# A change to a kernel

A Trainium2 kernel in raw Bass. Each change is traced through the code before it is run; then its result is given, and at the end why.

## The inputs

From the reference program:

~~~python
kernel_name = 'mk_adaln_d2_jaxref_r8_8b3d2b'
~~~

The reference program's inputs, by name, type and shape:

~~~text
L0_attn_x: float32 [8, 512, 128]
L0_attn_w_norm: float32 [128]
L0_attn_W_in: float32 [128, 96]
L0_attn_b_in: float32 [96]
L0_attn_W_x: float32 [32, 32]
L0_attn_b_x: float32 [32]
L0_attn_W_dt: float32 [32, 32]
L0_attn_b_dt: float32 [32]
L0_attn_W_out: float32 [32, 128]
L0_attn_b_out: float32 [128]
L0_ffn_W_r: float32 [128, 128]
L0_ffn_W_k: float32 [128, 128]
L0_ffn_W_v: float32 [128, 128]
L0_ffn_mu_r: float32 [128]
L0_ffn_mu_k: float32 [128]
L0_c: float32 [8, 128]
L0_wmod: float32 [128, 768]
L1_attn_Wq: float32 [128, 128]
L1_attn_Wk: float32 [128, 128]
L1_attn_Wv: float32 [128, 128]
L1_attn_Wo: float32 [128, 128]
L1_attn_bo: float32 [128]
L1_attn_denom_bias: float32 [1, 16, 1, 1]
L1_ffn_W_r: float32 [128, 128]
L1_ffn_W_k: float32 [128, 128]
L1_ffn_W_v: float32 [128, 128]
L1_ffn_mu_r: float32 [128]
L1_ffn_mu_k: float32 [128]
L1_c: float32 [8, 128]
L1_wmod: float32 [128, 768]
~~~

## The kernel

This version passes the check below. Parts that the changes do not touch are left out, as marked.

~~~python
from contextlib import ExitStack
import concourse.bass as bass
from concourse import mybir
ALU = mybir.AluOpType
ACT = mybir.ActivationFunctionType
AX_X = mybir.AxisListType.X
F32 = mybir.dt.float32
BF16 = mybir.dt.bfloat16
NB = 8
L = 512
D = 128
P = 128
NT = L // P
S = 32
H = 16
HD = D // H
HG = 4
NG = H // HG
NU = 10
HALF = 64
PARTS = 3
NS = PARTS * (PARTS + 1) // 2
KA = NS * HD
KB = KA + PARTS
NEG = -1.0e30
LOWEST = -3.0e38
LN_EPS = 1e-5
RMS_EPS = 1e-8
LOADS = 2 * (PARTS + 1)
READS = (1, 2, 3, 4, 6, 8, 10, 12, 14, 16)
NR = READS[-1]
WEIGH = ((0, 0, 256), (0, 256, 512), (1, 128, 320), (1, 320, 512), (2, 256, 512), (3, 384, 512))
PERIOD = NG * NU
DEPTH = 5
T_LOAD = 0
T_LN0 = 3
T_STD0 = 5
T_HAT0 = 6
T_H = 8
T_SQ = 11
T_SUM = 13
T_RMS = 14
T_XH = 16
T_HN = 17
T_GATE0 = 18
T_UZG = 19
T_UDT = 22
T_SCAN = 24
T_X1 = 27
T_LN1 = 28
T_STD1 = 30
T_HAT1 = 32
T_HC0 = 34
T_DIFF0 = 35
T_MIX0 = 37
T_R0 = 38
T_K0 = 40
T_KV0 = 42
T_X2 = 43
T_LN2 = 45
T_STD2 = 47
T_HAT2 = 48
T_HC1 = 50
T_Q = 52
T_K = 54
T_REST_Q = 54
T_REST_K = 59
T_PART2_Q = 56
T_PART2_K = 60
T_PART3_Q = 60
T_PART3_K = 61
T_V = 60
T_STORE = 62
T_STACK = 66
T_GATE1 = 67
T_ROW = 72
T_MAX = T_ROW + NU
T_COL = T_ROW + 2 * NU
T_PV = T_COL + NU + 1
T_TURN = T_PV + len(WEIGH)
T_LOAD_GB = T_TURN + NU * (NG - 1)
T_OC = T_TURN + NU * (NG - 1) + 4
T_X3 = T_OC + 2
T_LN3 = T_X3 + 1
T_STD3 = T_X3 + 3
T_GATE2 = T_X3 + 4
T_HAT3 = T_X3 + 5
T_HC2 = T_X3 + 7
T_DIFF1 = T_X3 + 8
T_MIX1 = T_X3 + 10
T_R1 = T_X3 + 12
T_K1 = T_X3 + 15
T_KV1 = T_X3 + 18
T_OUT = T_X3 + 20
assert T_OUT < PERIOD * DEPTH
def build(nc, x, w_in, w_norm, b_in, w_x, b_x, w_dt, b_dt, w_out, b_out, f0, c0T, wmod0,
          wqT, wkT, wvT, woT, bo, denom_bias, f1, c1T, wmod1, out):
    ctx = ExitStack()
    with ctx:
        def sb(name, shape, dt=F32):
            return ctx.enter_context(nc.sbuf_tensor(name, shape, dt))
        def bank(name):
            return ctx.enter_context(nc.psum_tensor(name, [P, 512], F32))
        mod_dram = nc.dram_tensor("mod_rows", (NB, 6 * D), F32).ap()
        q_dram = nc.dram_tensor("q_parts", (2, PARTS, HD, H, L), BF16).ap()
        k_dram = nc.dram_tensor("k_parts", (2, NS, HD, H, L), BF16).ap()
# ... lines 107 to 122 left out
        mod_row = sb("mod_row", [NB, 6, D])
        wq_sb = sb("wq_sb", [P, D])
        wk_sb = sb("wk_sb", [P, D])
        wv_sb = sb("wv_sb", [P, D])
        wo_sb = sb("wo_sb", [P, D])
# ... lines 128 to 132 left out
        gb1 = sb("gb1", [P, D])
        x_in = sb("x_in", [P, 2, NT, D])
        stats = [sb(f"stats{n}", [P, NT, 6]) for n in range(4)]
        mean_var = [sb(f"mean_var{n}", [P, NT, 2]) for n in range(4)]
        var_eps = [sb(f"var_eps{n}", [P, NT]) for n in range(4)]
        rstd = [sb(f"rstd{n}", [P, NT]) for n in range(4)]
        x_hat = [sb(f"x_hat{n}", [P, NT, D]) for n in range(4)]
        h_tok = sb("h_tok", [P, NT, D])
        h_sq = sb("h_sq", [P, NT, D])
        h_sum = sb("h_sum", [P, NT])
        h_mean = sb("h_mean", [P, NT])
        h_rms = sb("h_rms", [P, NT])
        h_norm = h_sq
        x_plus_h = x_hat[0]
        hn_ch = sb("hn_ch", [P, L])
        w_out_g = sb("w_out_g", [S + 1, D])
        g_tanh = sb("g_tanh", [S, L])
        uz = sb("uz", [2 * S, L])
        u_tanh = sb("u_tanh", [S, L])
        dt_tanh = sb("dt_tanh", [S, L])
        keep = sb("keep", [S, L])
        feed = sb("feed", [S, L])
        state = sb("state", [S, L])
        y = sb("y", [S + 1, L])
        gate_raw, gate_sign, gate_abs, gate_size = (t[0:NB, :].rearrange("b (k c) -> b k c", k=4)
                                                    for t in (keep, feed, state, u_tanh))
        x1 = sb("x1", [P, NT, D])
        x2 = sb("x2", [P, NT, D])
        x_bo = sb("x_bo", [P, 2, NT, D])
# ... lines 162 to 166 left out
        wv_g1 = sb("wv_g1", [P, D])
        h_ch = [sb(f"h_ch{n}", [P, 1 + L]) for n in range(3)]
        h_diff = [x_hat[1][:, :, :].rearrange("p t c -> p (t c)"), x_hat[3][:, :, :].rearrange("p t c -> p (t c)")]
        mix_k = h_diff
        ffn_out = [sb(f"ffn_out{n}", [P, NT, D]) for n in range(2)]
        mix_r = [t[:, :, :].rearrange("p t c -> p (t c)") for t in ffn_out]
        r_tanh = [sb(f"r_tanh{n}", [P, L]) for n in range(2)]
        k_sq = [sb(f"k_sq{n}", [P, L]) for n in range(2)]
        qk_full = sb("qk_full", [P, 2, L])
        qk_rest = sb("qk_rest", [P, 2, L])
        qk_part = sb("qk_part", [P, 2, PARTS, L], BF16)
# ... lines 178 to 188 left out
        o_tok = sb("o_tok", [P, NT, D])
# ... lines 190 to 193 left out
        front = bank("front")
        end = bank("end")
# ... lines 196 to 212 left out
        hc2_ps hc2_done diff1_done mix1_done r1_ps r1_done k1_ps k1_done ksq1_done kv1_ps kv1_done
        x4_done out_stored waited""".split()
        s = {name: ctx.enter_context(nc.semaphore(name)) for name in names}
        def floor0(count):
            return max(count, 0) if isinstance(count, int) else count
        def stand_alone(eng, count):
            if not isinstance(count, int):
                eng.sem_inc(s["waited"], 1)
        def over(t):
            return t.unsqueeze(1).broadcast_to([t.shape[0], NT, t.shape[1]])
        def along(t):
            return t.unsqueeze(2).broadcast_to([P, NT, D])
        def tiles(t):
            return t.rearrange("p (t c) -> p t c", t=NT)
        def group_at(T, start):
            if 0 <= T - start < PERIOD:
                return (T - start) // NU, (T - start) % NU
            return None, None
        def iterations(eng, stage):
            def body(i, parity):
                for slot in range(PERIOD):
                    for n in range(DEPTH):
                        b = i + 1 - n
                        if not isinstance(b, int) or 0 <= b < NB:
                            stage(b, (parity + 1 - n) % 2, PERIOD * n + slot)
# ... lines 238 to 248 left out
        def _(sp):
            def load(dst, src, name):
                sp.dma_start(dst, src).then_inc(s[name], 16)
            def col(v, lo, hi):
                return v[lo:hi].rearrange("(p o) -> p o", o=1)
            def load_x(b, q):
                load(x_in[:, q], x[bass.ds(b, 1)].rearrange("o (t p) c -> p (o t) c", p=P), "x_loaded")
            sp.sem_inc(s["out_stored"], 16)
# ... lines 257 to 270 left out
            load(w_out_sb[S:S + 1, :], b_out.rearrange("(o n) -> o n", o=1), "w_loaded")
            for dst, src in ((wq_sb, wqT), (wk_sb, wkT), (wv_sb, wvT), (wo_sb, woT)):
                load(dst[:, :], src, "w_loaded")
            load(bo_sb[:, :], bo.partition_broadcast(P), "w_loaded")
            load(exp_bias[:, :], denom_bias.rearrange("a h b c -> (a h b c)").partition_broadcast(P), "w_loaded")
            for n, f in enumerate((f0, f1)):
                for j in range(3):
                    load(ffn_w[:, n, j], f[j], "w_loaded")
                for j in range(2):
                    load(ffn_mu[:, n, j:j + 1], col(f[3 + j], 0, D), "w_loaded")
            sp.wait_ge(s["modrow_done"], 1)
            load(mod_dram.rearrange("b (k c) -> b k c", k=6), mod_row[:, :, :], "mod_stored")
            sp.wait_ge(s["mod_stored"], 16)
            sp.wait_ge(s["pool_const"], 7)
            def stage(b, q, T):
                if T == T_LOAD:
                    if not isinstance(b, int) or b > 0:
                        sp.wait_ge(s["xh_done"], floor0(b - 1))
                        stand_alone(sp, b)
                        sp.wait_ge(s["x_loaded"], 16 * b)
                        stand_alone(sp, b)
                        load_x(b, q)
                        sp.wait_ge(s["mod_loaded"], 16 * b)
                        stand_alone(sp, b)
                    sp.wait_ge(s["wog1_done"], floor0(b - 1))
                    stand_alone(sp, b)
                    row = mod_dram[bass.ds(b, 1), 0:5 * D].rearrange("o n -> (o n)").partition_broadcast(P)
                    load(mod[:, q].rearrange("p k c -> p (k c)"), row, "mod_loaded")
                if T == T_LOAD_GB:
                    sp.wait_ge(s["wg1_done"], b)
                    stand_alone(sp, b)
                    row = mod_dram[bass.ds(b, 1), 5 * D:].rearrange("o n -> (o n)").partition_broadcast(P)
                    load(gb1[:, :], row, "gb1_loaded")
                if T == T_STORE:
                    sp.wait_ge(s["part1_done"], 2 * (b + 1))
                    stand_alone(sp, b)
                    sp.wait_ge(s["part2_done"], 2 * (b + 1))
                    stand_alone(sp, b)
                    sp.wait_ge(s["part3_done"], 2 * (b + 1))
                    stand_alone(sp, b)
                    load(q_dram[q].rearrange("j d h l -> (d h) j l"), qk_part[:, 0], "parts_stored")
                    slot = 0
                    for part in range(PARTS):
# ... lines 314 to 316 left out
                        slot += n
                if T == T_STACK:
                    sp.wait_ge(s["parts_stored"], 16 * (1 + PARTS) * (b + 1))
                    stand_alone(sp, b)
                    sp.wait_ge(s["stacks_loaded"], 16 * LOADS * b)
                    stand_alone(sp, b)
                    sp.wait_ge(s["col_ready"], floor0(NU * NG * (b - 1)))
                    stand_alone(sp, b)
                    for half in range(2):
# ... lines 326 to 328 left out
                        for n in range(PARTS, 0, -1):
                            load(q_stack[row:row + HD * n, q],
                                 q_dram[q, 0:n].rearrange("j d (t s) l -> s (j d) t l", s=2)[half],
                                 "stacks_loaded")
                            row += HD * n
                g, k = group_at(T, T_MAX)
                if k == 3:
                    G = NG * b + g
# ... lines 337 to 345 left out
                if T == T_OUT:
                    sp.wait_ge(s["x4_done"], b + 1)
                    stand_alone(sp, b)
                    dst = out[bass.ds(b, 1)].rearrange("o (t p) c -> p (o t) c", p=P)
                    load(dst, x4[:, :, :], "out_stored")
            iterations(sp, stage)
            sp.wait_ge(s["out_stored"], 16 * (NB + 1))
        @block.gpsimd
        def _(pool):
# ... lines 355 to 371 left out
            def inv_std(n, b):
                pool.wait_ge(s[f"ln{n}_mv"], NT * (b + 1))
                stand_alone(pool, b)
                nc.gpsimd.tensor_scalar(var_eps[n][:, :], mean_var[n][:, :, 1], LN_EPS, None,
                                        ALU.add).then_inc(s[f"ln{n}_rs"], 1)
                pool.wait_ge(s[f"ln{n}_rs"], 2 * b + 1)
                stand_alone(pool, b)
                nc.gpsimd.tensor_tensor(rstd[n][:, :], var_eps[n][:, :], neg_half[:, :],
                                        ALU.pow).then_inc(s[f"ln{n}_rs"], 1)
            def diff(n, b):
                pool.wait_ge(s[f"hc{2 * n}_done"], b + 1)
                stand_alone(pool, b)
                nc.gpsimd.tensor_tensor(h_diff[n], h_ch[2 * n][:, 1:1 + L], h_ch[2 * n][:, 0:L],
                                        ALU.subtract).then_inc(s[f"diff{n}_done"], 1)
            def rest(n, b):
                pool.wait_ge(s["part1_done"], 2 * b + n + 1)
                stand_alone(pool, b)
                nc.gpsimd.tensor_tensor(qk_rest[:, n], qk_full[:, n], qk_part[:, n, 0],
                                        ALU.subtract).then_inc(s["rest_done"], 1)
            def last_part(n, b):
                pool.wait_ge(s["part2_done"], 2 * b + n + 1)
                stand_alone(pool, b)
                nc.gpsimd.tensor_tensor(qk_part[:, n, 2], qk_rest[:, n], qk_part[:, n, 1],
                                        ALU.subtract).then_inc(s["part3_done"], 1)
# ... lines 396 to 414 left out
            def stage(b, q, T):
# ... lines 416 to 421 left out
                if T == T_H:
# ... lines 423 to 425 left out
                    stand_alone(pool, b)
                    nc.gpsimd.tensor_tensor(x_hat[0][:, :, :], x_hat[0][:, :, :], over(mod[:, q, 1]),
                                            ALU.mult).then_inc(s["h_scaled"], 1)
                    pool.wait_ge(s["h_scaled"], b + 1)
                    stand_alone(pool, b)
                    nc.gpsimd.tensor_tensor(h_tok[:, :, :], x_hat[0][:, :, :], over(mod[:, q, 0]),
                                            ALU.add).then_inc(s["h_done"], 1)
                elif T == T_RMS:
                    pool.wait_ge(s["h_sum_done"], b + 1)
                    stand_alone(pool, b)
                    nc.gpsimd.tensor_scalar(h_mean[:, :], h_sum[:, :], 1.0 / D, RMS_EPS, ALU.mult,
                                            ALU.add).then_inc(s["rms_step"], 1)
                    pool.wait_ge(s["rms_step"], 2 * b + 1)
                    stand_alone(pool, b)
                    nc.gpsimd.tensor_tensor(h_rms[:, :], h_mean[:, :], neg_half[:, :],
                                            ALU.pow).then_inc(s["rms_step"], 1)
                    pool.wait_ge(s["rms_step"], 2 * b + 2)
                    stand_alone(pool, b)
                    nc.gpsimd.tensor_tensor(h_norm[:, :, :], h_tok[:, :, :], along(h_rms[:, :]),
                                            ALU.mult).then_inc(s["hn_done"], 1)
                elif T == T_XH:
                    nc.gpsimd.tensor_tensor(x_hat[0][:, :, :], h_tok[:, :, :], over(mod[:, q, 2]),
                                            ALU.mult).then_inc(s["gh_done"], 1)
                    pool.wait_ge(s["gh_done"], b + 1)
                    stand_alone(pool, b)
                    nc.gpsimd.tensor_tensor(x_plus_h[:, :, :], x_hat[0][:, :, :], x_in[:, q],
                                            ALU.add).then_inc(s["xh_done"], 1)
                elif T == T_GATE0:
                    nc.gpsimd.tensor_tensor(w_out_g[:, :], w_out_sb[:, :], mod[0:S + 1, q, 2],
                                            ALU.mult).then_inc(s["wog_done"], 1)
                    nc.gpsimd.tensor_tensor(wv_g0[:, :], ffn_w[:, 0, 2], mod[:, q, 3],
                                            ALU.mult).then_inc(s["wg0_done"], 1)
                elif T == T_DIFF0:
                    diff(0, b)
                elif T == T_X2:
                    pool.wait_ge(s["kv0_done"], b + 1)
                    stand_alone(pool, b)
                    nc.gpsimd.tensor_tensor(x2[:, :, :], x1[:, :, :], ffn_out[0][:, :, :],
                                            ALU.add).then_inc(s["x2_done"], 1)
                if T == T_REST_Q:
                    rest(0, b)
                if T == T_REST_K:
                    rest(1, b)
                if T == T_PART3_Q:
                    last_part(0, b)
                if T == T_PART3_K:
                    last_part(1, b)
                if T == T_GATE1:
                    pool.wait_ge(s["x3_done"], floor0(b - 1))
                    stand_alone(pool, b)
                    pool.wait_ge(s["x2_done"], b + 1)
                    stand_alone(pool, b)
                    nc.gpsimd.tensor_tensor(g_bo[:, :], bo_sb[:, :], mod[:, q, 4],
                                            ALU.mult).then_inc(s["gbo_done"], 1)
                    pool.wait_ge(s["gbo_done"], b + 1)
                    stand_alone(pool, b)
                    nc.gpsimd.tensor_tensor(x_bo[:, q], x2[:, :, :], over(g_bo[:, :]),
                                            ALU.add).then_inc(s["xbo_done"], 1)
                    nc.gpsimd.tensor_tensor(wo_g[:, q], wo_sb[:, :], mod[:, q, 4],
                                            ALU.mult).then_inc(s["wog1_done"], 1)
                elif T == T_GATE2:
                    pool.wait_ge(s["kv1_ps"], b)
                    stand_alone(pool, b)
                    pool.wait_ge(s["gb1_loaded"], 16 * (b + 1))
                    stand_alone(pool, b)
                    nc.gpsimd.tensor_tensor(wv_g1[:, :], ffn_w[:, 1, 2], gb1[:, :],
                                            ALU.mult).then_inc(s["wg1_done"], 1)
                elif T == T_DIFF1:
                    diff(1, b)
                elif T == T_OUT:
                    pool.wait_ge(s["kv1_done"], b + 1)
                    stand_alone(pool, b)
                    pool.wait_ge(s["out_stored"], 16 * (b + 1))
                    stand_alone(pool, b)
                    nc.gpsimd.tensor_tensor(x4[:, :, :], x3[:, :, :], ffn_out[1][:, :, :],
                                            ALU.add).then_inc(s["x4_done"], 1)
            iterations(pool, stage)
        @block.scalar
        def _(act):
            act.wait_ge(s["w_loaded"], 16 * N_WEIGHTS)
            nc.scalar.activation(c_tanh[:, :, :], c_sb[:, :, :], ACT.Tanh, scale=0.5).then_inc(s["c_tanh_done"], 1)
            nc.scalar.activation(exp_bias[:, :], exp_bias[:, :], ACT.Exp).then_inc(s["bias_exp"], 1)
            act.wait_ge(s["vec_const"], 1)
            act.wait_ge(s["mod_ready"], 1)
            def to_channels(n, b, src):
                act.wait_ge(s[f"hc{n}_ps"], b + 1)
                nc.scalar.activation(h_ch[n][:, 1:1 + L], src[:, :], ACT.Identity,
                                     scale=mod_col[:, n, bass.ds(b, 1)],
                                     bias=mod_col[:, n + 3, bass.ds(b, 1)]).then_inc(s[f"hc{n}_done"], 1)
            def ffn_r(n, b, src):
                act.wait_ge(s[f"r{n}_ps"], b + 1)
                nc.scalar.activation(r_tanh[n][:, :], src[:, :], ACT.Tanh, scale=0.5)\
                    .then_inc(s[f"r{n}_done"], 1)
            def ffn_k(n, b, src):
                act.wait_ge(s[f"k{n}_ps"], b + 1)
                nc.scalar.activation(k_sq[n][:, :], src[:, :], ACT.Relu).then_inc(s[f"k{n}_done"], 1)
                act.wait_ge(s[f"k{n}_done"], b + 1)
                nc.scalar.activation(k_sq[n][:, :], k_sq[n][:, :], ACT.Square).then_inc(s[f"ksq{n}_done"], 1)
            def first_part(n, b):
                act.wait_ge(s[("q_full", "k_full")[n]], b + 1)
                nc.scalar.activation(qk_part[:, n, 0], qk_full[:, n], ACT.Copy).then_inc(s["part1_done"], 1)
            def second_part(n, b):
                act.wait_ge(s["rest_done"], 2 * b + n + 1)
                nc.scalar.activation(qk_part[:, n, 1], qk_rest[:, n], ACT.Copy).then_inc(s["part2_done"], 1)
            def stage(b, q, T):
                g, k = group_at(T, T_COL)
                if k is not None:
                    G = NG * b + g
                    if k == 0:
                        act.wait_ge(s["pv_done"], floor0(G - 1))
                    act.wait_ge(s["col_ready"], NU * G + k + 1)
                    nc.scalar.activation(probs[:, g % 2, k], col_bank[k % 2][:, :], ACT.Exp)\
                        .then_inc(s["exp_done"], 1)
                if T == T_SQ:
                    act.wait_ge(s["h_done"], b + 1)
                    nc.scalar.activation(h_sq[:, :, :], h_tok[:, :, :], ACT.Square).then_inc(s["h_sq_done"], 1)
                elif T == T_HN:
                    act.wait_ge(s["hn_ps"], b + 1)
                    nc.scalar.activation(hn_ch[:, :], front[:, :], ACT.Copy).then_inc(s["hn_copied"], 1)
                elif T == T_UZG:
                    act.wait_ge(s["uzg_ps"], b + 1)
                    nc.scalar.activation(uz[:, :], front[0:2 * S, :], ACT.Identity, bias=b_uzg[0:2 * S, :])\
                        .then_inc(s["uz_done"], 1)
                    nc.scalar.activation(g_tanh[:, :], front[2 * S:3 * S, :], ACT.Tanh, scale=0.5,
                                         bias=b_uzg[2 * S:3 * S, :]).then_inc(s["g_done"], 1)
                elif T == T_UDT:
                    act.wait_ge(s["udt_ps"], b + 1)
                    nc.scalar.activation(dt_tanh[:, :], front[S:2 * S, :], ACT.Tanh, scale=0.5,
                                         bias=b_xdt[S:2 * S, :]).then_inc(s["dt_done"], 1)
                    nc.scalar.activation(u_tanh[:, :], front[0:S, :], ACT.Tanh, bias=b_xdt[0:S, :])\
                        .then_inc(s["ut_done"], 1)
                elif T == T_HC0:
                    to_channels(0, b, front)
                elif T == T_R0:
                    ffn_r(0, b, front)
                elif T == T_K0:
                    ffn_k(0, b, front)
                elif T == T_HC1:
                    to_channels(1, b, end)
                elif T == T_Q:
                    act.wait_ge(s["q_ps"], b + 1)
                    nc.scalar.activation(qk_full[:, 0], end[:, :], ACT.Copy, scale=HD ** -0.5)\
                        .then_inc(s["q_full"], 1)
                    first_part(0, b)
                elif T == T_K:
                    act.wait_ge(s["k_ps"], b + 1)
                    nc.scalar.activation(qk_full[:, 1], end[:, :], ACT.Copy).then_inc(s["k_full"], 1)
                    first_part(1, b)
                elif T == T_V:
                    act.wait_ge(s["pv_done"], floor0(NG * (b - 1)))
                    act.wait_ge(s["v_ps"], b + 1)
                    nc.scalar.activation(v_aug[:, q, :, :, 0:HD],
                                         end[:, :].rearrange("p (t h d) -> p t h d", t=NT, h=H),
                                         ACT.Copy).then_inc(s["v_done"], 1)
                elif T == T_OC:
                    act.wait_ge(s["oc_ps"], b + 1)
                    nc.scalar.activation(o_ch[:, :], end[:, :], ACT.Copy).then_inc(s["oc_done"], 1)
                elif T == T_HC2:
                    to_channels(2, b, end)
                elif T == T_R1:
                    ffn_r(1, b, end)
                elif T == T_K1:
                    ffn_k(1, b, end)
                if T == T_PART2_Q:
                    second_part(0, b)
                if T == T_PART2_K:
                    second_part(1, b)
                g, k = group_at(T, T_MAX)
                if k == 3:
                    G = NG * b + g
                    act.wait_ge(s["max_loaded"], floor0(16 * HG * (G - 1)))
                    act.wait_ge(s["max_ps"], G + 1)
                    nc.scalar.activation(max_rows[:, g % 2], turn_b[0:HG * PARTS * NT, 0:P],
                                         ACT.Copy).then_inc(s["max_copied"], 1)
                g, k = group_at(T, T_TURN)
                if k == 0:
                    G = NG * b + g
                    act.wait_ge(s["turn_ready"], G)
                    act.wait_ge(s["pv_done"], G + 1)
                    nc.scalar.activation(o_heads[:, :], pv_bank[:, :], ACT.Copy).then_inc(s["o_copied"], 1)
            iterations(act, stage)
        @block.tensor
        def _(pe):
            def turn4(src, dst, done):
                for t in range(NT):
                    mm = pe.transpose(dst[:, P * t:P * (t + 1)], src[:, t], ident[:, :])
                mm.then_inc(s[done], 1)
            def by_tile(dst, lhs, rhs, done):
                for t in range(NT):
                    mm = pe.matmul(dst[:, P * t:P * (t + 1)], lhs[:, P * t:P * (t + 1)], rhs,
                                   start=True, stop=True)
                mm.then_inc(s[done], 1)
# ... lines 618 to 630 left out
            def row_unit(b, q, g, k):
                G = NG * b + g
                read = NR * G + READS[k - 2] if k >= 2 else NR * (G - 1) + READS[NU - 2 + k]
                pe.wait_ge(s["row_read"], floor0(read))
                dst = row_bank[k % 2]
                def scores(c0, t, half, tile, start, stop):
                    rows = slice(HALF * half, HALF * half + KA)
                    return pe.matmul(dst[:, c0:c0 + P * (tile + 1)],
                                     q_stack[rows, q, t, P * tile:P * (tile + 1)],
                                     k_stack[rows, q, t, 0:P * (tile + 1)], start=start, stop=stop,
                                     skip_group_check=True)
# ... lines 642 to 650 left out
            def col_unit(b, q, g, k):
                G = NG * b + g
                if k == 0:
                    pe.wait_ge(s["max_loaded"], 16 * HG * (G + 1))
                pe.wait_ge(s["exp_done"], floor0(NU * G + k - 1))
                dst = col_bank[k % 2]
                def scores(c0, t, half, tile, start):
                    rows = slice(HALF * half, HALF * half + KB)
                    pe.matmul(dst[:, c0:c0 + L - P * tile], k_stack[rows, q, t, P * tile:P * (tile + 1)],
                              q_stack[rows, q, t, P * tile:L], start=start, stop=False,
                              skip_group_check=True)
                def mask(c0, m, stop):
                    return pe.matmul(dst[:, c0:c0 + P * m], identb[:, :],
                                     mask_col[:, 0:m, :].rearrange("p m c -> p (m c)"),
                                     start=False, stop=stop, skip_group_check=True)
# ... lines 666 to 678 left out
            def weigh(b, q, g, k):
                G = NG * b + g
                tile, lo, hi = WEIGH[k]
                if k == 0:
                    pe.wait_ge(s["o_copied"], G)
                    pe.wait_ge(s["exp_done"], NU * (G + 1))
                for head in range(HG):
                    unit, at = ((head, 0), (4 + head, 0), (8 + head % 2, 2 * P * (head // 2) - 2 * P),
# ... lines 687 to 693 left out
            def ffn_r(n, b, dst):
                pe.wait_ge(s[f"mix{n}_done"], 2 * b + 1)
                by_tile(dst, mix_r[n], ffn_w[:, n, 0], f"r{n}_ps")
            def ffn_k(n, b, dst):
                pe.wait_ge(s[f"r{n}_done"], b + 1)
                pe.wait_ge(s[f"mix{n}_done"], 2 * (b + 1))
                pe.matmul(dst[:, :], ffn_w[:, n, 1], mix_k[n], start=True, stop=True).then_inc(s[f"k{n}_ps"], 1)
            def stage(b, q, T):
                g, k = group_at(T, T_ROW)
                if k is not None:
                    if T == T_ROW:
                        pe.wait_ge(s["stacks_loaded"], 16 * LOADS * (b + 1))
                    row_unit(b, q, g, k)
                g, k = group_at(T, T_COL)
                if k is not None:
                    col_unit(b, q, g, k)
                g, k = group_at(T, T_MAX)
                if k == 3:
                    G = NG * b + g
                    pe.wait_ge(s["o_norm"], floor0(G - 2))
                    pe.wait_ge(s["max_split"], G + 1)
                    stand_alone(pe, G)
                    pe.transpose(turn_b[0:HG * PARTS * NT, 0:P],
                                 max_part[:, :, :, :].rearrange("p h j t -> p (h j t)"),
                                 identb[:, :]).then_inc(s["max_ps"], 1)
                g, k = group_at(T, T_PV)
                if k is not None and k < len(WEIGH):
                    weigh(b, q, g, k)
                g, k = group_at(T, T_TURN)
                if k == 1:
                    G = NG * b + g
                    pe.wait_ge(s["max_copied"], min(G + 3, NG * NB) if isinstance(G, int) else G + 3)
                    pe.wait_ge(s["o_norm"], G)
                    pe.wait_ge(s["o_copied"], G + 1)
                    turn4(tiles(o_heads[:, :]), turn, "turn_ready")
                if T == T_HN:
                    pe.wait_ge(s["kv0_done"], b)
                    pe.wait_ge(s["hn_done"], b + 1)
                    turn4(h_norm, front, "hn_ps")
                elif T == T_UZG:
                    pe.wait_ge(s["hn_copied"], b + 1)
                    pe.matmul(front[0:3 * S, :], w_in_sb[:, :], hn_ch[:, :],
                              start=True, stop=True).then_inc(s["uzg_ps"], 1)
                elif T == T_UDT:
                    pe.wait_ge(s["g_done"], b + 1)
                    pe.wait_ge(s["uz_done"], b + 1)
                    stand_alone(pe, b)
                    pe.matmul(front[0:2 * S, :], w_xdt[:, :], uz[:, :],
                              start=True, stop=True).then_inc(s["udt_ps"], 1)
                elif T == T_X1:
                    pe.wait_ge(s["ut_done"], b + 1)
                    pe.wait_ge(s["y_done"], b + 1)
                    pe.wait_ge(s["wog_done"], b + 1)
                    by_tile(front, y, w_out_g[:, :], "out_ps")
                elif T == T_HC0:
                    pe.wait_ge(s["x1_done"], b + 1)
                    pe.wait_ge(s["ln1_hat"], NT * (b + 1))
                    turn4(x_hat[1], front, "hc0_ps")
                elif T == T_R0:
                    ffn_r(0, b, front)
                elif T == T_K0:
                    ffn_k(0, b, front)
                elif T == T_KV0:
                    pe.wait_ge(s["ksq0_done"], b + 1)
                    pe.wait_ge(s["wg0_done"], b + 1)
                    by_tile(front, k_sq[0], wv_g0[:, :], "kv0_ps")
                elif T == T_HC1:
                    pe.wait_ge(s["kv1_done"], floor0(b - 2))
                    pe.wait_ge(s["ln2_hat"], NT * (b + 1))
                    turn4(x_hat[2], end, "hc1_ps")
                elif T == T_Q:
                    pe.wait_ge(s["hc1_done"], b + 1)
                    pe.matmul(end[:, :], wq_sb[:, :], h_ch[1][:, 1:],
                              start=True, stop=True).then_inc(s["q_ps"], 1)
                elif T == T_K:
                    pe.wait_ge(s["q_full"], b + 1)
                    pe.matmul(end[:, :], wk_sb[:, :], h_ch[1][:, 1:],
                              start=True, stop=True).then_inc(s["k_ps"], 1)
                elif T == T_V:
                    pe.wait_ge(s["k_full"], b + 1)
                    by_tile(end, h_ch[1][:, 1:], wv_sb[:, :], "v_ps")
                elif T == T_OC:
                    pe.wait_ge(s["v_done"], min(b + 3, NB) if isinstance(b, int) else b + 3)
                    pe.wait_ge(s["o_norm"], NG * (b + 1))
                    turn4(o_tok, end, "oc_ps")
                elif T == T_X3:
                    pe.wait_ge(s["oc_done"], b + 1)
                    pe.wait_ge(s["wog1_done"], b + 1)
                    by_tile(end, o_ch, wo_g[:, q], "wo_ps")
                elif T == T_HC2:
                    pe.wait_ge(s["x3_done"], b + 1)
                    pe.wait_ge(s["ln3_hat"], NT * (b + 1))
                    turn4(x_hat[3], end, "hc2_ps")
                elif T == T_R1:
                    ffn_r(1, b, end)
                elif T == T_K1:
                    ffn_k(1, b, end)
                elif T == T_KV1:
                    pe.wait_ge(s["ksq1_done"], b + 1)
                    pe.wait_ge(s["wg1_done"], b + 1)
                    by_tile(end, k_sq[1], wv_g1[:, :], "kv1_ps")
            iterations(pe, stage)
        @block.vector
        def _(dve):
            nc.vector.memset(y[S:S + 1, :], 1.0).then_inc(s["vec_fill"], 1)
            for n in range(3):
                nc.vector.memset(h_ch[n][:, 0:1], 0.0).then_inc(s["vec_fill"], 1)
            for n in range(2):
                nc.vector.memset(v_aug[:, n, :, :, HD + 1:], 0.0).then_inc(s["vec_fill"], 1)
                nc.vector.memset(v_aug[:, n, :, :, HD:HD + 1], 1.0).then_inc(s["vec_fill"], 1)
            dve.wait_ge(s["c_tanh_done"], 1)
            nc.vector.scalar_tensor_tensor(c_silu[:, :, :], c_tanh[:, :, :], 1.0, c_sb[:, :, :], ALU.add,
# ... lines 806 to 827 left out
            nc.vector.scalar_tensor_tensor(mod_row[:, 2:6], gate_sign, -1.0, gate_size,
                                           ALU.add, ALU.mult).then_inc(s["modrow_done"], 1)
            dve.wait_ge(s["modcol_ps"], 1)
            nc.vector.tensor_scalar(mod_col[:, 0:3], front[:, 0:3 * NB].rearrange("p (k b) -> p k b", k=3),
                                    1.0, None, ALU.add).then_inc(s["gate_step"], 1)
            nc.vector.tensor_copy(mod_col[:, 3:6], front[:, 3 * NB:6 * NB].rearrange("p (k b) -> p k b", k=3))\
                .then_inc(s["mod_ready"], 1)
# ... lines 835 to 851 left out
            def ln_stats(n, b, src, half):
                for t in range(2 * half, 2 * half + 2):
                    nc.vector.bn_stats(stats[n][:, t], src[:, t]).then_inc(s[f"ln{n}_stat"], 1)
                if half == 0:
                    return
                dve.wait_ge(s[f"ln{n}_stat"], NT * (b + 1))
                stand_alone(dve, b)
                for t in range(NT):
                    nc.vector.bn_aggr(mean_var[n][:, t], stats[n][:, t]).then_inc(s[f"ln{n}_mv"], 1)
            def normalize(n, b, src, half):
                dve.wait_ge(s[f"ln{n}_rs"], 2 * (b + 1))
                for t in range(2 * half, 2 * half + 2):
                    nc.vector.tensor_scalar(x_hat[n][:, t], src[:, t], mean_var[n][:, t, 0:1],
                                            rstd[n][:, t:t + 1], ALU.subtract,
                                            ALU.mult).then_inc(s[f"ln{n}_hat"], 1)
            def mix(n, b, dst, j):
                dve.wait_ge(s[f"diff{n}_done"], b + 1)
                nc.vector.scalar_tensor_tensor(dst[n], h_diff[n], ffn_mu[:, n, j:j + 1], h_ch[2 * n][:, 0:L],
                                               ALU.mult, ALU.add).then_inc(s[f"mix{n}_done"], 1)
            def ffn_gate(n, b, src):
                dve.wait_ge(s[f"r{n}_done"], b + 1)
                dve.wait_ge(s[f"kv{n}_ps"], b + 1)
                nc.vector.scalar_tensor_tensor(ffn_out[n][:, :, :], tiles(r_tanh[n][:, :]), 1.0,
                                               tiles(src[:, :]), ALU.add, ALU.mult)\
                    .then_inc(s[f"kv{n}_done"], 1)
            def masked_max(dst, src):
                keys = src.shape[1]
                nc.vector.tensor_tensor_reduce(src, src, mask_row[:, L - keys:], 1.0, LOWEST, ALU.add,
                                               ALU.max, dst).then_inc(s["row_read"], 1)
            def stage(b, q, T):
                g, k = group_at(T, T_ROW)
                if k is not None:
                    G = NG * b + g
                    if k == 0:
                        dve.wait_ge(s["max_split"], floor0(G - 1))
                    dve.wait_ge(s["row_ready"], NU * G + k + 1)
                    stand_alone(dve, G)
                    src, dst = row_bank[k % 2], row_max[:, g % 2]
# ... lines 890 to 894 left out
                    else:
                        masked_max(dst[:, k - 8, 1:2], src[:, 0:2 * P])
                        masked_max(dst[:, k - 6, 1:2], src[:, 2 * P:])
                g, k = group_at(T, T_TURN)
                if k == 2:
                    G = NG * b + g
                    dve.wait_ge(s["turn_ready"], G + 1)
                    heads = turn[:, :].rearrange("p (t h c) -> p t h c", t=NT, h=HG)
                    nc.vector.tensor_tensor(denom[:, :, :], heads[:, :, :, HD],
                                            over(exp_bias[:, HG * g:HG * (g + 1)]), ALU.add)\
                        .then_inc(s["denom_step"], 1)
                    dve.wait_ge(s["denom_step"], 2 * G + 1)
                    nc.vector.reciprocal(denom_inv[:, :, :], denom[:, :, :]).then_inc(s["denom_step"], 1)
                    dve.wait_ge(s["denom_step"], 2 * G + 2)
                    dst = o_tok[:, :, D // NG * g:D // NG * (g + 1)].rearrange("p t (h d) -> p t h d", h=HG)
                    nc.vector.tensor_tensor(dst, heads[:, :, :, 0:HD],
                                            denom_inv[:, :, :].unsqueeze(3).broadcast_to([P, NT, HG, HD]),
                                            ALU.mult).then_inc(s["o_norm"], 1)
                for n, (src, ready) in enumerate(((x_in[:, q], "x_loaded"), (x1, "x1_done"), (x2, "x2_done"),
                                                  (x3, "x3_done"))):
                    start = (T_LN0, T_LN1, T_LN2, T_LN3)[n]
                    if T in (start, start + 1):
                        if T == start:
                            dve.wait_ge(s[ready], (16 if n == 0 else 1) * (b + 1))
                        ln_stats(n, b, src, T - start)
                    start = (T_HAT0, T_HAT1, T_HAT2, T_HAT3)[n]
                    if T in (start, start + 1):
                        normalize(n, b, src, T - start)
                if T == T_SUM:
                    dve.wait_ge(s["h_sq_done"], b + 1)
                    nc.vector.tensor_reduce(h_sum[:, :], h_sq[:, :, :], AX_X, ALU.add)\
                        .then_inc(s["h_sum_done"], 1)
                elif T == T_SCAN:
                    dve.wait_ge(s["dt_done"], b + 1)
                    nc.vector.tensor_scalar(keep[:, :], dt_tanh[:, :], -0.5, 0.5, ALU.mult, ALU.add)\
                        .then_inc(s["scan_step"], 1)
                    dve.wait_ge(s["ut_done"], b + 1)
                    nc.vector.scalar_tensor_tensor(feed[:, :], dt_tanh[:, :], 1.0, u_tanh[:, :], ALU.add,
                                                   ALU.mult).then_inc(s["scan_step"], 1)
                elif T == T_SCAN + 1:
                    dve.wait_ge(s["scan_step"], 3 * b + 2)
                    nc.vector.tensor_tensor_scan(state[:, :], keep[:, :], feed[:, :], 0.0, ALU.mult, ALU.add)\
                        .then_inc(s["scan_step"], 1)
                elif T == T_SCAN + 2:
                    dve.wait_ge(s["scan_step"], 3 * b + 3)
                    dve.wait_ge(s["g_done"], b + 1)
                    nc.vector.scalar_tensor_tensor(y[0:S, :], g_tanh[:, :], 1.0, state[:, :], ALU.add,
                                                   ALU.mult).then_inc(s["y_done"], 1)
                elif T == T_X1:
                    dve.wait_ge(s["xh_done"], b + 1)
                    dve.wait_ge(s["out_ps"], b + 1)
                    nc.vector.tensor_tensor(x1[:, :, :], x_plus_h[:, :, :], tiles(front[:, :]), ALU.add)\
                        .then_inc(s["x1_done"], 1)
                elif T == T_MIX0:
                    mix(0, b, mix_r, 0)
                elif T == T_MIX0 + 1:
                    mix(0, b, mix_k, 1)
                elif T == T_KV0:
                    ffn_gate(0, b, front)
                elif T == T_X3:
                    dve.wait_ge(s["x4_done"], b)
                    dve.wait_ge(s["xbo_done"], b + 1)
                    dve.wait_ge(s["wo_ps"], b + 1)
                    nc.vector.tensor_tensor(x3[:, :, :], x_bo[:, q], tiles(end[:, :]), ALU.add)\
                        .then_inc(s["x3_done"], 1)
                elif T == T_MIX1:
                    mix(1, b, mix_r, 0)
                elif T == T_MIX1 + 1:
                    mix(1, b, mix_k, 1)
                elif T == T_KV1:
                    ffn_gate(1, b, end)
            iterations(dve, stage)
N_WEIGHTS = 4 + 9 + 4 + 2 + 2 * 5
_INS = ["L0_attn_x", "L0_attn_W_in", "L0_attn_w_norm", "L0_attn_b_in", "L0_attn_W_x", "L0_attn_b_x",
        "L0_attn_W_dt", "L0_attn_b_dt", "L0_attn_W_out", "L0_attn_b_out"]
_FFN = ["W_r", "W_k", "W_v", "mu_r", "mu_k"]
_TURNED = ("W_r", "W_k", "W_v", "Wq", "Wk", "Wv", "Wo", "_c")
def kernel(**inputs):
# ... lines 973 to 978 left out
    def give(name):
        a = _np.asarray(inputs[name])
        if name.endswith(("Wq", "Wk")):
            a = a.reshape(H, HD, D).transpose(1, 0, 2).reshape(D, D)
        if name.endswith(_TURNED):
            a = a.T
        a = _np.ascontiguousarray(a)
        arrays[f"in_{name}"] = a
        return nc.dram_tensor(f"in_{name}", a.shape, _mybir.dt.from_np(a.dtype), kind="ExternalInput").ap()
# ... lines 988 to 993 left out
    out = nc.dram_tensor("out", (NB, L, D), F32, kind="ExternalOutput").ap()
# ... lines 995 to 998 left out
~~~

## The check

Each version is built for the chip and then run in the instruction-level simulator with its race detector on. The run must end, and the outputs must be finite and agree with the reference within bounds. A version can fail by a data race, a semaphore race, a deadlock, NaN or inf, wrong values, a read of memory that it has not written, or a refusal by the build. The simulator fills memory that was never written with NaN and refuses most reads of bytes that still belong to an earlier tile.

## Change 1, to the kernel above

~~~diff
--- before.py
+++ after.py
@@ -36,51 +36,52 @@
 T_LN0 = 3
 T_STD0 = 5
 T_HAT0 = 6
-T_H = 8
-T_SQ = 11
-T_SUM = 13
-T_RMS = 14
-T_XH = 16
-T_HN = 17
-T_GATE0 = 18
-T_UZG = 19
-T_UDT = 22
-T_SCAN = 24
-T_X1 = 27
-T_LN1 = 28
-T_STD1 = 30
-T_HAT1 = 32
-T_HC0 = 34
-T_DIFF0 = 35
-T_MIX0 = 37
-T_R0 = 38
-T_K0 = 40
-T_KV0 = 42
-T_X2 = 43
-T_LN2 = 45
-T_STD2 = 47
-T_HAT2 = 48
-T_HC1 = 50
-T_Q = 52
-T_K = 54
-T_REST_Q = 54
-T_REST_K = 59
-T_PART2_Q = 56
-T_PART2_K = 60
-T_PART3_Q = 60
-T_PART3_K = 61
-T_V = 60
-T_STORE = 62
-T_STACK = 66
-T_GATE1 = 67
-T_ROW = 72
+T_MOD = 22
+T_H = 25
+T_SQ = 29
+T_SUM = 33
+T_RMS = 40
+T_XH = 42
+T_HN = 43
+T_GATE0 = 44
+T_UZG = 45
+T_UDT = 48
+T_SCAN = 50
+T_X1 = 53
+T_LN1 = 54
+T_STD1 = 56
+T_HAT1 = 58
+T_HC0 = 60
+T_DIFF0 = 61
+T_MIX0 = 63
+T_R0 = 64
+T_K0 = 66
+T_KV0 = 68
+T_X2 = 69
+T_LN2 = 71
+T_STD2 = 73
+T_HAT2 = 74
+T_HC1 = 76
+T_Q = 78
+T_K = 80
+T_REST_Q = 80
+T_REST_K = 85
+T_PART2_Q = 82
+T_PART2_K = 86
+T_PART3_Q = 86
+T_PART3_K = 87
+T_V = 86
+T_STORE = 88
+T_STACK = 92
+T_GATE1 = 101
+T_ROW = 98
 T_MAX = T_ROW + NU
 T_COL = T_ROW + 2 * NU
 T_PV = T_COL + NU + 1
 T_TURN = T_PV + len(WEIGH)
 T_LOAD_GB = T_TURN + NU * (NG - 1)
-T_OC = T_TURN + NU * (NG - 1) + 4
-T_X3 = T_OC + 2
+T_OC = T_TURN + NU * (NG - 1) + 12
+T_X3 = T_OC + 3
 T_LN3 = T_X3 + 1
 T_STD3 = T_X3 + 3
 T_GATE2 = T_X3 + 4
@@ -91,7 +92,7 @@
 T_R1 = T_X3 + 12
 T_K1 = T_X3 + 15
 T_KV1 = T_X3 + 18
-T_OUT = T_X3 + 20
+T_OUT = T_X3 + 19
 assert T_OUT < PERIOD * DEPTH
 def build(nc, x, w_in, w_norm, b_in, w_x, b_x, w_dt, b_dt, w_out, b_out, f0, c0T, wmod0,
           wqT, wkT, wvT, woT, bo, denom_bias, f1, c1T, wmod1, out):
@@ -290,6 +291,8 @@
                         sp.wait_ge(s["x_loaded"], 16 * b)
                         stand_alone(sp, b)
                         load_x(b, q)
+                if T == T_MOD:
+                    if not isinstance(b, int) or b > 0:
                         sp.wait_ge(s["mod_loaded"], 16 * b)
                         stand_alone(sp, b)
                     sp.wait_ge(s["wog1_done"], floor0(b - 1))
@@ -297,8 +300,6 @@
                     row = mod_dram[bass.ds(b, 1), 0:5 * D].rearrange("o n -> (o n)").partition_broadcast(P)
                     load(mod[:, q].rearrange("p k c -> p (k c)"), row, "mod_loaded")
                 if T == T_LOAD_GB:
-                    sp.wait_ge(s["wg1_done"], b)
-                    stand_alone(sp, b)
                     row = mod_dram[bass.ds(b, 1), 5 * D:].rearrange("o n -> (o n)").partition_broadcast(P)
                     load(gb1[:, :], row, "gb1_loaded")
                 if T == T_STORE:
@@ -484,8 +485,6 @@
                     nc.gpsimd.tensor_tensor(wo_g[:, q], wo_sb[:, :], mod[:, q, 4],
                                             ALU.mult).then_inc(s["wog1_done"], 1)
                 elif T == T_GATE2:
-                    pool.wait_ge(s["kv1_ps"], b)
-                    stand_alone(pool, b)
                     pool.wait_ge(s["gb1_loaded"], 16 * (b + 1))
                     stand_alone(pool, b)
                     nc.gpsimd.tensor_tensor(wv_g1[:, :], ffn_w[:, 1, 2], gb1[:, :],
@@ -561,15 +560,15 @@
                 elif T == T_K0:
                     ffn_k(0, b, front)
                 elif T == T_HC1:
-                    to_channels(1, b, end)
+                    to_channels(1, b, front)
                 elif T == T_Q:
                     act.wait_ge(s["q_ps"], b + 1)
-                    nc.scalar.activation(qk_full[:, 0], end[:, :], ACT.Copy, scale=HD ** -0.5)\
+                    nc.scalar.activation(qk_full[:, 0], front[:, :], ACT.Copy, scale=HD ** -0.5)\
                         .then_inc(s["q_full"], 1)
                     first_part(0, b)
                 elif T == T_K:
                     act.wait_ge(s["k_ps"], b + 1)
-                    nc.scalar.activation(qk_full[:, 1], end[:, :], ACT.Copy).then_inc(s["k_full"], 1)
+                    nc.scalar.activation(qk_full[:, 1], front[:, :], ACT.Copy).then_inc(s["k_full"], 1)
                     first_part(1, b)
                 elif T == T_V:
                     act.wait_ge(s["pv_done"], floor0(NG * (b - 1)))
@@ -727,7 +726,7 @@
                     pe.wait_ge(s["o_copied"], G + 1)
                     turn4(tiles(o_heads[:, :]), turn, "turn_ready")
                 if T == T_HN:
-                    pe.wait_ge(s["kv0_done"], b)
+                    pe.wait_ge(s["k_full"], b)
                     pe.wait_ge(s["hn_done"], b + 1)
                     turn4(h_norm, front, "hn_ps")
                 elif T == T_UZG:
@@ -758,19 +757,19 @@
                     pe.wait_ge(s["wg0_done"], b + 1)
                     by_tile(front, k_sq[0], wv_g0[:, :], "kv0_ps")
                 elif T == T_HC1:
-                    pe.wait_ge(s["kv1_done"], floor0(b - 2))
+                    pe.wait_ge(s["kv0_done"], b + 1)
                     pe.wait_ge(s["ln2_hat"], NT * (b + 1))
-                    turn4(x_hat[2], end, "hc1_ps")
+                    turn4(x_hat[2], front, "hc1_ps")
                 elif T == T_Q:
                     pe.wait_ge(s["hc1_done"], b + 1)
-                    pe.matmul(end[:, :], wq_sb[:, :], h_ch[1][:, 1:],
+                    pe.matmul(front[:, :], wq_sb[:, :], h_ch[1][:, 1:],
                               start=True, stop=True).then_inc(s["q_ps"], 1)
                 elif T == T_K:
                     pe.wait_ge(s["q_full"], b + 1)
-                    pe.matmul(end[:, :], wk_sb[:, :], h_ch[1][:, 1:],
+                    pe.matmul(front[:, :], wk_sb[:, :], h_ch[1][:, 1:],
                               start=True, stop=True).then_inc(s["k_ps"], 1)
                 elif T == T_V:
-                    pe.wait_ge(s["k_full"], b + 1)
+                    pe.wait_ge(s["kv1_done"], floor0(b - 2))
                     by_tile(end, h_ch[1][:, 1:], wv_sb[:, :], "v_ps")
                 elif T == T_OC:
                     pe.wait_ge(s["v_done"], min(b + 3, NB) if isinstance(b, int) else b + 3)
@@ -952,7 +951,7 @@
                 elif T == T_KV0:
                     ffn_gate(0, b, front)
                 elif T == T_X3:
-                    dve.wait_ge(s["x4_done"], b)
+                    dve.wait_ge(s["out_stored"], 16 * (b + 1))
                     dve.wait_ge(s["xbo_done"], b + 1)
                     dve.wait_ge(s["wo_ps"], b + 1)
                     nc.vector.tensor_tensor(x3[:, :, :], x_bo[:, q], tiles(end[:, :]), ALU.add)\
~~~

### Trace

1. The diff, hunk by hunk.
- Stage constants: T_LOAD, T_LN0, T_STD0 and T_HAT0 stay at 0, 3, 5, 6. T_MOD = 22 is new. T_H 8→25, T_SQ 11→29, T_SUM 13→33. T_RMS through T_STORE, T_STACK and T_ROW move by 26. T_GATE1 goes 67→101. T_OC gets +12 instead of +4, T_X3 = T_OC + 3, T_OUT = T_X3 + 19.
- SP: the load of `mod[:, q]` moves from T_LOAD to T_MOD. The `wg1_done` wait before the `gb1` load goes.
- Pool: the `kv1_ps` wait before the write of `wv_g1` goes.
- ACT: HC1, Q and K read `front` instead of `end`.
- PE: HN waits `k_full`; HC1 waits `kv0_done`; HC1, Q and K write `front`; V waits `kv1_done`.
- DVE: T_X3 waits `out_stored` instead of `x4_done`.

2. Numbers. PERIOD = 40. The printed part of `iterations` runs `stage(b, ..., PERIOD * n + slot)` with b = i+1-n, so stage T of batch b stands at place 40b+T in every engine's program, up to a constant. T_ROW = 98, T_MAX = 108, T_COL = 118, T_PV = 129, T_TURN = 135, T_LOAD_GB = 165, T_OC = 177, T_X3 = 180, T_GATE2 = 184, T_HC2 = 187, T_KV1 = 198, T_OUT = 199. The assert 199 < 200 holds.

3. T_MOD: is slot q of `mod` free? Batch b waits `wog1_done` >= b-1, so batch b-2 has finished `wo_g`, at 101-80 = 21 in b's places, just before 22. For b = 2 the count is 1, and batch 0 supplies it. The wait `mod_loaded` >= 16*b keeps one load in flight. The wait for `mod_loaded` ahead of H lies in partly omitted lines. The move itself closes on `wog1_done`.

4. `gb1` without `wg1_done`. Batch b loads at 165. SP already passed T_OUT of b-1 at 159, with `sp.wait_ge(s["x4_done"], b + 1)`, that is count b. The add behind it waited `kv1_done`, that gate waited `kv1_ps`, and that matmul waited `wg1_done`. The last reader of `gb1` is therefore finished. For b = 1, x4 of batch 0 covers it; for b = 7, batch 6 does. Closed by the x4 wait.

5. `wv_g1` without `kv1_ps`. Pool writes at 184. At 159 it waited `kv1_done` for b-1, which follows the matmul that read `wv_g1`. Closed.

6. The `front` bank. HN at 43 through K at 80 spans 37 places, and HN of b+1 stands at 83 with `pe.wait_ge(s["k_full"], b)`. HC1 waits `kv0_done` (DVE's read of `front`), Q waits `hc1_done`, K waits `q_full`. Each overwrite follows the previous read. One matmul output is 512 fp32, one bank, as before. Closed.

7. The `end` bank. V of b at 86 waits `kv1_done` >= b-2, that is batch b-3, whose KV1 is at 198-120 = 78. OC of b at 177 waits `v_done` >= b+3, and V of b+2 is at 166. V of b+3 is at 206, after KV1 at 198. Closed. V's operand `h_ch[1]` is covered by Q's wait on `hc1_done`, earlier on PE.

8. T_X3 with `out_stored` >= 16*(b+1). SP's first `sem_inc` gives 16, so b = 0 passes. For b = 1 the value 32 needs store 0, which waited `x4_done` >= 1. The old order is implied. Only one store is in flight. Closed.

9. `x_hat[0]` is also `x_plus_h`, with one copy. T_HAT0 stayed at 6. Is it still free when batch b+1 normalizes? For b = 0: XH at 42 writes `x_plus_h`; X1 at 53 reads it on DVE. Batch 1's `normalize` stands at 46 and 47 and writes `x_hat[n][:, t]` with n = 0. Its one wait is `ln0_rs`, from STD0 at 45 on Pool. So DVE replaces x plus the gated h of batch 0 by the normalized x of batch 1 before X1 reads. In the passing version X1 was at 27, ahead of 46. The result is finite wrong data in x1 for batches 0 to 6; batch 7 has no successor.

10. Is that also unordered? Between 47 and 53 DVE waits on no `ln0_hat`. An order could be argued through `y_done`, a later DVE increment that PE waits for before `out_ps`. That depends on whether later completions vouch for earlier ones, so this site is surely wrong but not surely a race.

11. `o_tok`, one copy, with T_OC moved away from T_TURN. DVE writes a quarter of it at T_TURN + 2 + 10g, that is 137, 147, 157, 167. For b = 0 the last write is at 167, and OC at 177 reads all of it: `turn4(o_tok, end, "oc_ps")`. Batch 1's first write stands at 137+40 = 177. Before the change OC stood at 143 and that write at 111+40 = 151. Is there still an order between read and write?

12. The write side: `dve.wait_ge(s["turn_ready"], G + 1)` with G = 4, then two `denom_step` waits on DVE itself, then the multiply into columns 0:32 of `o_tok`. `turn_ready` = 5 comes from PE's T_TURN + 1 of batch 1, at 136+40 = 176. On PE this stands one place before OC of batch 0 at 177. The signal that releases DVE therefore fires before the OC transposes are even issued. In the passing version that turn was at 150 and OC at 143, so in-order matmul completion put OC first.

13. The read side: PE waits `v_done` >= 3 and `o_norm` >= 4. Both concern older events, and neither holds off DVE's fifth multiply. `oc_ps` goes to ACT only; DVE next meets its chain through `wo_ps` at T_X3, place 180, after the write. DVE's other work at slot 17 adds no wait on OC. The omitted row lines concern `row_bank`, and `row_ready` signals there come from row units; row work of batch 2 ends at 137+80 = 217, so units run around slot 17. In `iterations` the newer batch's row part of a slot precedes OC on PE, so such a signal at 177 or earlier cannot vouch for OC either. Engines run in parallel unless a semaphore stands between them, as the Trainium skill states in "Trainium Architecture — The Big Picture". The read of columns 0:32 and the write are unordered. A middle trip, b = 3, repeats this with G = 16. Batch 7 has no successor.

14. Remaining places. `wo_g` and `x_bo` at GATE1 wait x3 of b-2, at 100 against 101. `v_aug` waits PV of b-2, at 84 against 86. `h_sq` is read by PE at 43 and rewritten at 69 behind `hn_ps`. No wait points to a later place, so no cycle appears.

15. Weighing. Two faults stand. The clobbered `x_plus_h` gives wrong values, seen only when outputs are compared. The `o_tok` overwrite by DVE against PE's OC transposes has no semaphore path on any schedule, and the race detector meets it during the run. The forecast is a data race, with wrong values behind it.

Verdict before the run: it fails with a data race (chance of passing: 3 in 100).

### Result

The version failed with a data race.

~~~text
RaceCondition: Single-core race (core 0)
WRITE(o_tok) without proper synchronization with prior op READ(o_tok) which is PE instruction #563, but this WRITE is only synchronized with PE instructions through #558.
Prior Instruction I-3575 :  PE Matmult wait:S[o_norm]>=R[PE_tmp_3260] out=[dt.float32@end_set:[[512, 128], [1, 128]]] in=[dt.float32@ident_set:[[128, 128], [1, 128]], dt.float32@o_tok_set:[[512, 128], [1, 128]]] start_tensor_calc=True stop_tensor_calc=True is_transpose=True tile_size=(128, 128) tile_position=(0, 0) 
Current Instruction I-6724 : DVE TensorTensor wait:S[denom_step]>=R[DVE_tmp_6721] out=[dt.float32@o_tok_set:[[512, 128], [128, 4], [1, 32]]] in=[dt.float32@turn_set:[[512, 128], [32, 16], [1, 8]], dt.float32@denom_inv_set:[[16, 128], [1, 16], [0, 8]]] op=AluOpType.mult  update:S[o_norm]++1
~~~

## Trying a fix

Steps 11 to 13 found it: I-3575 is the `T_OC` transpose reading `o_tok`, PE #563; I-6724 is DVE's `o_norm` multiply, ordered only through #558. `T_OC` is to precede the next batch's turn at 176. Step 9's `x_hat[0]` overwrite is mended through `T_HAT0` as well.

~~~diff
--- before.py
+++ after.py
@@ -36,5 +36,5 @@
 T_LN0 = 3
 T_STD0 = 5
-T_HAT0 = 6
+T_HAT0 = 14
 T_MOD = 22
 T_H = 25
@@ -81,6 +81,6 @@
 T_TURN = T_PV + len(WEIGH)
 T_LOAD_GB = T_TURN + NU * (NG - 1)
-T_OC = T_TURN + NU * (NG - 1) + 12
-T_X3 = T_OC + 3
+T_OC = T_TURN + NU * (NG - 1) + 10
+T_X3 = T_OC + 5
 T_LN3 = T_X3 + 1
 T_STD3 = T_X3 + 3
~~~

`T_OC` at 175 puts its transposes ahead of the turn at 176 whose `turn_ready` releases DVE; `T_X3` stays 180. The last quarter at 167 and the V two batches on at 166 still come earlier. `T_HAT0` at 14 puts the next normalize at 54, after X1 at 53 and before H at 65. Every printed wait still points backwards. The remaining risk is a left-out line or another fault that the race hid; a pass is likely. Chance of passing: 84 in 100.

The patched version failed with a data race.

~~~text
RaceCondition: Single-core race (core 0)
WRITE(x_hat0) without proper synchronization with prior op READ(x_hat0) which is DVE instruction #54, but this WRITE is only synchronized with DVE instructions through #53.
Prior Instruction I-6142 : DVE TensorTensor wait:S[out_ps]>=1 out=[dt.float32@x1_set:[[512, 128], [1, 512]]] in=[dt.float32@x_hat0_set:[[512, 128], [1, 512]], dt.float32@front_set:[[512, 128], [1, 512]]] op=AluOpType.add  update:S[x1_done]++1
[cut]
~~~

### A second try, on top of the first

The `o_tok` message is gone, and a new one about `x_hat0` shows. Step 9's cause holds, but the first patch fell short there. The message is cut; the prior access is X1's addition I-6142, DVE #54, which reads `x_plus_h` in `x_hat[0]`. The writer is likely the next batch's `normalize`. `T_HAT0` at 14 puts it at place 54, one after X1 at 53. At equal places `iterations` runs the newer batch first, so it precedes the older batch's LN1 at 54, which waits `x1_done`. Order is known only through #53, and program order on one engine is not completion. With `T_HAT0` at 15 both halves, 55 and 56, follow that wait, at count 1 for the first pair. A separate wait inside `normalize` would serve too, but the constant needs no new instruction.

~~~diff
--- before.py
+++ after.py
@@ -36,5 +36,5 @@
 T_LN0 = 3
 T_STD0 = 5
-T_HAT0 = 14
+T_HAT0 = 15
 T_MOD = 22
 T_H = 25
~~~

At 54 DVE waits `x1_done` for the older batch, so X1's read of `x_hat[0]` has ended before the newer `normalize` at 55. H at 65 still follows, and the statistics are rewritten only at 44, after `normalize` at 15 and 16 and the `h_sq_done` wait at 33. No wait is added, so no cycle can come of it. The run may not have reached the moved OC, which leaves some risk of another race. Chance of passing: 85 in 100.

The patched version passed the check.

The pass confirms both constants together, not either alone; the version was not run on a chip. It cures both faults by stage placement: OC gives up two of its places of delay, while `T_X3` stays 180. The normalize relies on LN1's wait standing just before it. "the statistics are rewritten only at 44" is false: `stats[0]` is rewritten from 43, `mean_var[0]` at 44, `rstd[0]` at 45. "No wait is added, so no cycle can come of it" does not follow either: a moved stage raises its signals behind other waits, which can close a cycle; here the run ended. That H, and through it `h_sq_done`, waits for the normalize rests on left-out lines. The writer of the second race is in the cut part of the message; only `T_HAT0` differs between the two tries, and the pass bears the normalize out.

## Why change 1 failed

The deciding rule is the one that step 13 takes from the Trainium skill, "Trainium Architecture — The Big Picture": engines run in parallel and only semaphores order them. A matmul's signal vouches for the matmuls before it on PE, which complete in program order, not for those that come later. In the passing kernel the next batch's turn at 150 followed OC at 143 on PE, and so protected the one copy of `o_tok`.

The second rule: a place later on the same engine does not show that an earlier read has ended; a wait on that read's semaphore does. Before the change X1 at 27 and LN1's `x1_done` wait at 28 both stood ahead of the next normalize at 46.

A chip has the same unordered pair, so `o_tok` could be overwritten before PE reads it; not run.

The trace in hindsight. The forecast was right, and steps 11 to 13 decided it. Step 13's remark about row units leans on left-out lines; the message's bound settles that nothing there ordered the pair. Step 12 says more than the code gives with "before the OC transposes are even issued": they may already be queued, and the signal only does not wait for them. Step 9's wrong values follow from the printed code, but no run reported them. The race on `x_hat0` after the first try is a different one: there X1 came first, and the overwrite did not wait for its read to end. Step 10's doubt, whether the original placement was also a race, is not settled for a chip; the first run went past X1 of batch 0 and reported none there.

To carry over. When stages of a software pipeline with one-copy buffers are moved, recompute for each buffer the place of the last read against the next batch's first write, one period later. Check that the wait releasing the writer follows that read, directly or through a chain of semaphores that starts with the read's own signal or, where a compute instruction reads, with the signal of a later compute instruction or drain in the reader's program, and that a writer on the reader's own engine also stands behind a wait or an explicit drain that shows the read has ended.
